# A change to a kernel

A Trainium2 kernel in Tile. Each change is traced through the code before it is run; then its result is given, and at the end why.

## The inputs

The reference program's inputs, by name, type and shape:

~~~text
L0_attn_x: float32 [16, 256, 128]
L0_attn_Wq: float32 [128, 128]
L0_attn_Wk: float32 [128, 128]
L0_attn_Wv: float32 [128, 128]
L0_attn_Wo: float32 [128, 128]
L0_ffn_Wr: float32 [8, 128]
L0_ffn_A: float32 [8, 64, 128]
L0_ffn_Bw: float32 [8, 128, 64]
L1_attn_Wq: float32 [128, 128]
L1_attn_Wk: float32 [128, 128]
L1_attn_Wv: float32 [128, 256]
L1_attn_Wg: float32 [128, 256]
L1_attn_Wo: float32 [256, 128]
L1_attn_gn_weight: float32 [64]
L1_ffn_Wqkv: float32 [6, 128, 3072]
L1_ffn_q_scale: float32 [6, 64]
L1_ffn_k_scale: float32 [6, 64]
L1_ffn_Wo: float32 [6, 1024, 128]
L1_ffn_ln_g: float32 [6, 128]
L1_ffn_ln_b: float32 [6, 128]
L1_ffn_W1: float32 [6, 128, 682]
L1_ffn_b1: float32 [6, 682]
L1_ffn_W2: float32 [6, 341, 128]
L1_ffn_b2: float32 [6, 128]
~~~

## The kernel

This version passes the check below. Parts that the changes do not touch are left out, as marked.

~~~python
import math
from contextlib import ExitStack
import numpy as np
import concourse.bass as bass
import concourse.tile as tile
from concourse import mybir
from concourse._compat import with_exitstack
F32 = mybir.dt.float32
AF = mybir.ActivationFunctionType
ALU = mybir.AluOpType
AX = mybir.AxisListType
P = 128
NSEQ, T, D = 16, 256, 128
NPAIR = NSEQ // 2
NEG = -1.0e30
EPS = 1e-5
H0, D0 = 16, 8
NE, RANK, TOPK = 8, 64, 2
H1, DK1, DV1 = 4, 32, 64
DEPTH, H2, D2, WIN = 6, 16, 64, 32
# ... lines 21 to 40 stand in the diff
    cs = np.concatenate([np.cos(f), np.cos(f)], 1)
    sn = np.concatenate([-np.sin(f), np.sin(f)], 1)
    for name, a in (("rcos", cs), ("rsin", sn)):
        two = np.stack([a * DK1**-0.5, a], 1)
        full = np.broadcast_to(two[:, :, None, :], (T, 2, H1, DK1))
        c[name] = full.reshape(2, P, -1).transpose(1, 0, 2).reshape(P, -1)
    gam = 1.0 - np.exp2(-5.0 - np.arange(H1))
    rows = []
    for g in gam:
        for kt in range(2):
            rel = np.arange(kt * P, T)[None, :] - (kt * P + i)[:, None]
# ... lines 52 to 66 stand in the diff
    before = (e[None, :] < e[:, None]).astype(np.float64).reshape(1, -1)
# ... lines 68 to 74 stand in the diff
    x_tok = a["x"].rearrange("(g s) (t p) d -> g p (s t) d", s=2, p=P)
    out_tok = out.rearrange("(g s) (t p) d -> g p (s t) d", s=2, p=P)
# ... lines 77 to 86 stand in the diff
    def evac(dst, src):
        flip[0] ^= 1
        if flip[0]:
            nc.scalar.copy(dst, src)
        else:
            nc.vector.tensor_copy(dst, src)
    def load_consts(pool, names, array):
        whole = pool.tile([P, sum(widths[n] for n in names)], F32, name=f"c_{names[0]}")
        nc.scalar.dma_start(out=whole, in_=array)
        got, at = {}, 0
        for n in names:
# ... lines 98 to 108 stand in the diff
    nc.gpsimd.memset(eps, EPS)
    def rstd_of(pool, var, n, name):
        sd = pool.tile([P, n], F32, tag="sd", name=f"sd_{name}")
        nc.scalar.activation(sd, var, AF.Sqrt, bias=eps)
        rs = pool.tile([P, n], F32, tag="rs", name=f"rs_{name}")
        nc.vector.reciprocal(rs, sd)
        return rs
    def layernorm(pool, src, name):
        st = pool.tile([P, 4, 6], F32, tag="ln_st", name=f"st_{name}")
        mv = pool.tile([P, 4, 2], F32, tag="ln_mv", name=f"mv_{name}")
        for k in range(4):
            nc.vector.bn_stats(st[:, k, :], src[:, k, :])
            nc.vector.bn_aggr(mv[:, k, :], st[:, k, :])
        rs = rstd_of(pool, mv[:, :, 1], 4, name)
        z = pool.tile([P, 4, D], F32, tag="ln_z", name=f"z_{name}")
        for k in range(4):
            nc.vector.tensor_scalar(
                z[:, k, :], src[:, k, :], mv[:, k, 0:1], rs[:, k : k + 1], ALU.subtract, ALU.mult
            )
        return z
    def transposed(z, name):
        ps = bank(ps_tr, f"tr_{name}")
        for k in range(4):
            nc.tensor.transpose(ps[:, k * P : (k + 1) * P], z[:, k, :], ident)
        return ps
    def first_attention(g, w, wk):
        z = layernorm(wk, xn[g], f"a{g}")
        zT = wk.tile([P, 512], F32, tag="zT", name=f"zTa{g}")
        evac(zT, transposed(z, f"a{g}"))
        qT = wk.tile([P, 4, 512], F32, tag="a_qT", name=f"qTa{g}")
        kT = wk.tile([P, 4, 512], F32, tag="a_kT", name=f"kTa{g}")
        for ch in range(4):
            ps = bank(ps_pj, f"paq{g}_{ch}")
            nc.tensor.matmul(ps, lhsT=w["wq"][:, ch, :], rhs=zT, start=True, stop=True)
            nc.scalar.mul(qT[:, ch, :], ps, 1.0 / math.sqrt(D0))
            ps = bank(ps_pj, f"pak{g}_{ch}")
            nc.tensor.matmul(ps, lhsT=w["wk"][:, ch, :], rhs=zT, start=True, stop=True)
            nc.vector.tensor_copy(kT[:, ch, :], ps)
        v = wk.tile([P, 4, D], F32, tag="a_v", name=f"va{g}")
        ps = bank(ps_pj, f"pav{g}")
        for k in range(4):
            nc.tensor.matmul(
                ps[:, k * P : (k + 1) * P], lhsT=zT[:, k * P : (k + 1) * P], rhs=w["wv"], start=True, stop=True
            )
        evac(v.rearrange("p k d -> p (k d)"), ps)
        on = wk.tile([P, 4, D], F32, tag="a_on", name=f"on{g}")
        for s in range(2):
            for tt in range(2):
                nk = (tt + 1) * P
                nh = 4 // (tt + 1)
                q0 = s * T + tt * P
                o = bank(ps_o, f"oa{g}_{s}{tt}")
                sums = wk.tile([P, H0], F32, tag="a_sum", name=f"sum{g}_{s}{tt}")
                steps = [(r, c0) for r in range(4) for c0 in range(0, 4, nh)]
                def scores(r, c0):
                    ps = bank(ps_s, f"sa{g}_{s}{tt}_{r}{c0}")[:, :512].rearrange("p (h k) -> p h k", h=nh)
                    rows = slice(32 * r, 32 * r + D0)
                    for n in range(nh):
                        nc.tensor.matmul(
                            ps[:, n, :],
                            lhsT=qT[rows, c0 + n, q0 : q0 + P],
                            rhs=kT[rows, c0 + n, s * T : s * T + nk],
                            start=True,
                            stop=True,
                        )
                    sm = wk.tile([P, 512], F32, tag="a_sm", bufs=3, name=f"sm{g}_{s}{tt}_{r}{c0}")
                    sm = sm.rearrange("p (h k) -> p h k", h=nh)
                    mask = w["mask0"][:, 0:P] if tt == 0 else w["mask0"][:, P : 3 * P]
                    nc.vector.tensor_tensor(sm, ps, mask[:, None, :].to_broadcast([P, nh, nk]), ALU.add)
                    mx = wk.tile([P, 4], F32, tag="a_mx", bufs=3, name=f"mx{g}_{s}{tt}_{r}{c0}")
                    nc.vector.tensor_reduce(mx[:, :nh], sm, AX.X, ALU.max, negate=True)
                    for n in range(nh):
                        h = 4 * (c0 + n) + r
                        nc.scalar.activation(
                            sm[:, n, :], sm[:, n, :], AF.Exp, bias=mx[:, n : n + 1], accum_out=sums[:, h : h + 1]
                        )
                    return sm
                def values(r, c0, sm):
                    pt = bank(ps_tr, f"pta{g}_{s}{tt}_{r}{c0}")
                    for n in range(nh):
                        for kt in range(tt + 1):
                            at = (n * (tt + 1) + kt) * P
                            nc.tensor.transpose(pt[:, at : at + P], sm[:, n, kt * P : (kt + 1) * P], ident)
                    pT = wk.tile([P, 512], F32, tag="a_pT", bufs=3, name=f"pT{g}_{s}{tt}_{r}{c0}")
                    evac(pT, pt)
                    for n in range(nh):
                        h = 4 * (c0 + n) + r
                        for kt in range(tt + 1):
                            at = (n * (tt + 1) + kt) * P
                            nc.tensor.matmul(
                                o[:, h * D0 : (h + 1) * D0],
                                lhsT=pT[:, at : at + P],
                                rhs=v[:, 2 * s + kt, h * D0 : (h + 1) * D0],
                                start=(kt == 0),
                                stop=(kt == tt),
                            )
                before = None
                for r, c0 in steps:
                    sm = scores(r, c0)
                    if before is not None:
                        values(*before)
                    before = (r, c0, sm)
                values(*before)
                rec = wk.tile([P, H0], F32, tag="a_rec", name=f"rec{g}_{s}{tt}")
                nc.vector.reciprocal(rec, sums)
                nc.vector.tensor_tensor(
                    on[:, 2 * s + tt, :].rearrange("p (h d) -> p h d", h=H0),
                    o[:, :D].rearrange("p (h d) -> p h d", h=H0),
                    rec[:, :, None].to_broadcast([P, H0, D0]),
                    ALU.mult,
                )
        oT = wk.tile([P, 512], F32, tag="zT", name=f"oTa{g}")
        evac(oT, transposed(on, f"oa{g}"))
        y = bank(ps_o, f"ya{g}")
        for k in range(4):
            nc.tensor.matmul(
                y[:, k * P : (k + 1) * P], lhsT=oT[:, k * P : (k + 1) * P], rhs=w["wo"], start=True, stop=True
            )
        xf = xn[g].rearrange("p k d -> p (k d)")
        nc.vector.tensor_tensor(xf, xf, y, ALU.add)
    def mixture(g, w, wk):
        z = layernorm(wk, xn[g], f"m{g}")
        zT = wk.tile([P, 512], F32, tag="zT", name=f"zTm{g}")
        evac(zT, transposed(z, f"m{g}"))
        def small(n, tag):
            return wk.tile([2, n], F32, tag=f"m_{tag}", name=f"{tag}{g}")
        pl = bank(ps_o, f"pl{g}")
        nc.tensor.matmul(pl[0:2, 0:NE], lhsT=zT[:, 0:512:T], rhs=w["wr"], start=True, stop=True)
        lg = small(NE, "lg")
        nc.vector.tensor_copy(lg, pl[0:2, 0:NE])
        mine = lg[:, :, None].to_broadcast([2, NE, NE])
        other = lg[:, None, :].to_broadcast([2, NE, NE])
# ... lines 241 to 245 left out
        nc.vector.tensor_tensor(eq, eq, w["before"][0:2, :], ALU.mult)
        nc.vector.tensor_tensor(gt, gt, eq, ALU.add)
        rank, chosen = small(NE, "rank"), small(NE, "chosen")
        nc.vector.tensor_reduce(rank, gt3, AX.X, ALU.add)
        nc.vector.tensor_scalar(chosen, rank, TOPK - 0.5, None, ALU.is_lt)
        mx, ex, sm = small(1, "mx"), small(NE, "ex"), small(1, "sm")
        nc.vector.tensor_reduce(mx, lg, AX.X, ALU.max, negate=True)
        nc.scalar.activation(ex, lg, AF.Exp, bias=mx)
        nc.vector.tensor_tensor(ex, ex, chosen, ALU.mult)
        nc.vector.tensor_reduce(sm, ex, AX.X, ALU.add)
        nc.vector.reciprocal(sm, sm)
        gate = small(NE, "gate")
        nc.vector.tensor_scalar(gate, ex, sm, None, ALU.mult)
        pg = bank(ps_o, f"pg{g}")
        nc.tensor.matmul(pg[0:NE, 0:2], lhsT=gate, rhs=ident[0:2, 0:2], start=True, stop=True)
        gT = wk.tile([NE, 2], F32, tag="m_gT", name=f"gT{g}")
        nc.vector.tensor_copy(gT, pg[0:NE, 0:2])
        pe = bank(ps_o, f"pe{g}")
        for ch in range(4):
# ... lines 265 to 274 left out
        for ch in range(4):
            ps = bank(ps_pj, f"pm{g}_{ch}")
            nc.tensor.matmul(ps, lhsT=w["wa"][:, ch * P : (ch + 1) * P], rhs=zT, start=True, stop=True)
            nc.scalar.mul(mid[:, ch, 0:T], ps[:, 0:T], gcol[:, 2 * ch : 2 * ch + 1])
            nc.vector.tensor_scalar(mid[:, ch, T:512], ps[:, T:512], gcol[:, 2 * ch + 1 : 2 * ch + 2], None, ALU.mult)
        y = bank(ps_o, f"ym{g}")
# ... lines 281 to 289 left out
        nc.gpsimd.tensor_tensor(xn[g], xn[g], z, ALU.add)
        xf = xn[g].rearrange("p k d -> p (k d)")
        nc.vector.tensor_tensor(xf, xf, y, ALU.add)
    def retention(g, w, wk):
        z = layernorm(wk, xn[g], f"r{g}")
        zT = wk.tile([P, 512], F32, tag="zT", name=f"zTr{g}")
        evac(zT, transposed(z, f"r{g}"))
        v = wk.tile([P, 4, 2 * D], F32, tag="r_v", name=f"vr{g}")
        gs = wk.tile([P, 4, 2 * D], F32, tag="r_g", name=f"gr{g}")
        for k in range(4):
            ps = bank(ps_pj, f"pvg{g}_{k}")
            nc.tensor.matmul(ps, lhsT=zT[:, k * P : (k + 1) * P], rhs=w["wvg"], start=True, stop=True)
            nc.vector.tensor_copy(v[:, k, :], ps[:, 0 : 2 * D])
            nc.scalar.activation(gs[:, k, :], ps[:, 2 * D : 4 * D], AF.Silu)
        oT = wk.tile([P, 2, 512], F32, tag="r_oT", name=f"oTr{g}")
        for s in range(2):
            ps = bank(ps_pj, f"pqk{g}_{s}")
            for tt in range(2):
                at = s * T + tt * P
                nc.tensor.matmul(
                    ps[:, tt * T : (tt + 1) * T], lhsT=zT[:, at : at + P], rhs=w["wqk"], start=True, stop=True
                )
            t1 = wk.tile([P, 512], F32, tag="r_t1", name=f"t1r{g}_{s}")
            t2 = wk.tile([P, 512], F32, tag="r_t2", name=f"t2r{g}_{s}")
            nc.vector.tensor_tensor(t1, ps, w["rcos"], ALU.mult)
            half = "p (n s d) -> p n s d"
            nc.vector.tensor_tensor(
                t2.rearrange(half, s=2, d=DK1 // 2),
                ps.rearrange(half, s=2, d=DK1 // 2)[:, :, ::-1, :],
                w["rsin"].rearrange(half, s=2, d=DK1 // 2),
                ALU.mult,
            )
            nc.gpsimd.tensor_tensor(t1, t1, t2, ALU.add)
            tr = transposed(t1.rearrange("p (k d) -> p k d", k=4), f"qk{g}_{s}")
            qk = wk.tile([P, 2, 2, P], F32, tag="r_qk", name=f"qk{g}_{s}")
            evac(qk.rearrange("p t k n -> p (t k n)"), tr)
            o = bank(ps_o, f"or{g}_{s}")
            attn = []
            for h in range(H1):
                sc = bank(ps_s, f"sr{g}_{s}_{h}")
                rows = slice(DK1 * h, DK1 * (h + 1))
                nc.tensor.matmul(sc[:, 0:T], lhsT=qk[rows, 0, 1, :], rhs=qk[rows, :, 0, :], start=True, stop=True)
                nc.tensor.matmul(
                    sc[:, T : T + P], lhsT=qk[rows, 1, 1, :], rhs=qk[rows, 1, 0, :], start=True, stop=True
                )
                at = wk.tile([P, T + P], F32, tag="r_at", bufs=6, name=f"at{g}_{s}_{h}")
                nc.vector.tensor_tensor(
                    at, sc[:, 0 : T + P], w["decay"][:, h * (T + P) : (h + 1) * (T + P)], ALU.mult
                )
                attn.append(at)
            for h in range(H1):
                for tt in range(2):
                    oh = o[:, tt * T + h * DV1 : tt * T + (h + 1) * DV1]
                    for kt in range(tt + 1):
                        cols = slice(T, T + P) if kt else slice(tt * P, (tt + 1) * P)
                        nc.tensor.matmul(
                            oh,
                            lhsT=attn[h][:, cols],
                            rhs=v[:, 2 * s + kt, h * DV1 : (h + 1) * DV1],
                            start=(kt == 0),
                            stop=(kt == tt),
                        )
            sq = wk.tile([P, 512], F32, tag="r_sq", name=f"sq{g}_{s}")
            nc.scalar.activation(sq, o, AF.Square)
            ms = wk.tile([P, 8], F32, tag="r_ms", name=f"ms{g}_{s}")
            nc.vector.tensor_reduce(ms, sq.rearrange("p (n d) -> p n d", d=DV1), AX.X, ALU.add)
            nc.vector.tensor_scalar(ms, ms, 1.0 / DV1, None, ALU.mult)
            rs = rstd_of(wk, ms, 8, f"r{g}_{s}")
            on = wk.tile([P, 4, P], F32, tag="r_on", name=f"onr{g}_{s}")
            nc.vector.tensor_tensor(
                on.rearrange("p a (n d) -> p (a n) d", d=DV1),
                o.rearrange("p (n d) -> p n d", d=DV1),
                rs[:, :, None].to_broadcast([P, 8, DV1]),
                ALU.mult,
            )
            onf = on.rearrange("p a d -> p (a d)")
            nc.gpsimd.tensor_tensor(onf, onf, gs[:, 2 * s : 2 * s + 2, :].rearrange("p k d -> p (k d)"), ALU.mult)
            tr = transposed(on, f"onr{g}_{s}")
            nc.scalar.mul(
                oT[:, :, s * T : (s + 1) * T].rearrange("p c (t n) -> p t c n", t=2),
# ... lines 370 to 372 left out
        y = bank(ps_o, f"yr{g}")
        for k in range(4):
            for ch in range(2):
                nc.tensor.matmul(
                    y[:, k * P : (k + 1) * P],
                    lhsT=oT[:, ch, k * P : (k + 1) * P],
                    rhs=w["wo1"][:, ch, :],
                    start=(ch == 0),
                    stop=(ch == 1),
                )
        xf = xn[g].rearrange("p k d -> p (k d)")
        nc.vector.tensor_tensor(xf, xf, y, ALU.add)
    xs = []
    for g in range(NPAIR):
        xt = xres.tile([P, 2, XW], F32, name=f"xs{g}")
        nc.gpsimd.memset(xt[:, :, 0 : WIN + 1], 0.0)
# ... lines 389 to 395 stand in the diff
            ("wk", [P, 4, P], a["wk0"].rearrange("m (c n) -> m c n", c=4)),
            ("wv", [P, P], a["wv0"]),
            ("wo", [P, P], a["wo0"]),
            ("wr", [P, NE], a["wr"]),
            ("wa", [P, NE * RANK], a["wa"]),
            ("wb", [P, 4, D], a["wb"].rearrange("(c p) h -> p c h", p=P)),
            ("wqk", [P, 2 * P], a["wqk1"]),
            ("wvg", [P, 4 * P], a["wvg1"]),
            ("wo1", [P, 2, D], a["wo1"].rearrange("(c p) n -> p c n", p=P)),
            ("gn", [P, 1], a["gn"]),
        ):
            w[name] = ew.tile(shape, F32, name=f"w_{name}")
            nc.scalar.dma_start(out=w[name], in_=src)
        for g in range(NPAIR):
            first_attention(g, w, wk)
            if g > 0:
                mixture(g - 1, w, wk)
            if g > 1:
                retention(g - 2, w, wk)
        mixture(NPAIR - 1, w, wk)
# ... lines 416 to 421 stand in the diff
                lo, hi = xs_halves(g, s)
                nc.scalar.copy(lo, ps[0:64, s * T : (s + 1) * T])
                nc.vector.tensor_copy(hi, ps[64:128, s * T : (s + 1) * T])
# ... lines 425 to 604 stand in the diff
            )
        for hf, dst in enumerate(xs_halves(g, s)):
            nc.vector.tensor_tensor(dst, dst, y[64 * hf : 64 * hf + 64, 0:T], ALU.add)
# ... lines 608 to 614 stand in the diff
        z = layernorm(s2, nat.rearrange("p (k d) -> p k d", k=4), f"f{l}_{g}")
        zT = s2.tile([P, 512], F32, tag="f_zT", bufs=1, name=f"fz{l}_{g}")
# ... lines 617 to 632 stand in the diff
        for hf in range(2):
            rows = slice(64 * hf, 64 * hf + 64)
            old = xs[g][rows, :, WIN + hf : WIN + hf + T]
            nc.vector.scalar_tensor_tensor(
                end[rows] if last else old,
                y[rows, :].rearrange("p (s t) -> p s t", s=2),
                vec[rows, 8:9],
                old,
                ALU.add,
                ALU.add,
# ... lines 643 to 651 stand in the diff
    for u, (l, q) in enumerate(units):
        if q == 0:
            load_rest(l, weights[l])
            if l + 1 < DEPTH:
                weights[l + 1] = load_layer(l + 1)
        now = ready
        if u + 1 < len(units):
            nl, nq = units[u + 1]
            ready = project(u + 1, weights[nl], nq)
        attend(u, weights[l], q, *now)
        if q % 2 == 1:
            feed_forward(l, weights[l], q // 2)
def kernel(**inputs):
    import concourse.bacc as _bacc
    from concourse.bass_utils import run_bass_kernel_spmd as _run
    f = {k: np.asarray(v) for k, v in inputs.items()}
    consts = _tables()
    widths = {k: v.shape[1] for k, v in consts.items()}
    def spread(wt):
        padded = np.zeros((D, 4, 4, 32), wt.dtype)
        padded[..., :D0] = wt.T.reshape(D, 4, 4, D0)
        return padded.reshape(D, 512)
    vecs = np.zeros((P, DEPTH, NVEC), np.float32)
    b1 = f["L1_ffn_b1"]
    for n, (f0, m) in enumerate(FFC):
        vecs[:m, :, n] = b1[:, f0 : f0 + m].T
# ... lines 678 to 683 stand in the diff
        "early": np.concatenate([consts[n] for n in _EARLY], 1),
        "wq0": spread(f["L0_attn_Wq"]),
        "wk0": spread(f["L0_attn_Wk"]),
        "wv0": f["L0_attn_Wv"].T,
        "wo0": f["L0_attn_Wo"].T,
        "wr": f["L0_ffn_Wr"].T,
        "wa": f["L0_ffn_A"].transpose(2, 0, 1).reshape(D, NE * RANK),
        "wb": f["L0_ffn_Bw"].transpose(0, 2, 1).reshape(NE * RANK, D),
        "wqk1": np.concatenate([f["L1_attn_Wq"], f["L1_attn_Wk"]], 1),
        "wvg1": np.concatenate([f["L1_attn_Wv"], f["L1_attn_Wg"]], 1),
# ... lines 694 to 702 stand in the diff
    nc = _bacc.Bacc("TRN2", target_bir_lowering=False, num_devices=1)
    sent, args = {}, {}
    for name, v in arrays.items():
        v = np.ascontiguousarray(v)
        sent[f"in_{name}_dram"] = v
        args[name] = nc.dram_tensor(f"in_{name}_dram", v.shape, mybir.dt.from_np(v.dtype), kind="ExternalInput").ap()
    out = nc.dram_tensor("out_0_dram", (NSEQ, T, D), F32, kind="ExternalOutput").ap()
    with tile.TileContext(nc) as tc:
        kernel_body(tc, args, widths, out)
    r = _run(nc, [sent], core_ids=[0])
    return r.results[0]["out_0_dram"]
~~~

## The check

Each version is built for the chip and then run in the instruction-level simulator with its race detector on. The run must end, and the outputs must be finite and agree with the reference within bounds. A version can fail by a data race, a semaphore race, a deadlock, NaN or inf, wrong values, a read of memory that it has not written, or a refusal by the build. The simulator fills memory that was never written with NaN and refuses most reads of bytes that still belong to an earlier tile. Tile gives a tile its slot at its first write; tiles of one tag take their slots in the order in which the code first writes them, while other ready work may be reordered; a deadlock over slots is found when the kernel is built.

## Change 1, to the kernel above

~~~diff
--- before.py
+++ after.py
@@ -21,20 +21,21 @@
 INNER = H2 * D2
 FF = int(D * 4 * 2 / 3)
 FFC = [(0, 128), (128, 128), (256, FF - 256)]
-KW = 64 + WIN
 XW = WIN + T + 1
 NVEC = 9
+NRING, NV = 9, 11
 def _tables():
     c = {}
     c["ident"] = np.eye(P)
     i = np.arange(P)
     diag = np.where(i[None, :] > i[:, None], NEG, 0.0)
     c["mask0"] = np.concatenate([diag, np.zeros((P, P)), diag], 1)
-    qi = i[:, None] % 64
-    col = np.arange(KW)[None, :]
+    qi = i[:, None] % WIN
+    col = np.arange(2 * WIN)[None, :]
     band = (col >= qi) & (col <= qi + WIN)
-    first = band & ((i[:, None] >= 64) | (col >= WIN))
-    c["band"] = np.where(np.stack([first, band], 1), 0.0, NEG).reshape(P, 2 * KW)
+    first = band & ((i[:, None] >= WIN) | (col >= WIN))
+    band = np.where(np.stack([first, band], 1), 0.0, NEG)
+    c["band"] = np.repeat(band[:, :, None, :], 4, 2).reshape(P, 512)
     t = np.arange(T, dtype=np.float64)
     inv = 1.0 / 10000.0 ** (np.arange(0, DK1, 2) / DK1)
     f = np.outer(t, inv)
@@ -52,15 +53,21 @@
             rows.append(np.where(rel >= 0, g ** np.maximum(rel, 0), 0.0))
     c["decay"] = np.concatenate(rows, 1)
     half = np.arange(0, D2, 2, dtype=np.float64)
-    f = t[:, None] * (1.0 / 10000.0 ** (half / D2))[None, :]
+    f = (1.0 / 10000.0 ** (half / D2))[:, None] * t[None, :]
     base = (half + 0.4 * D2) / (1.4 * D2)
-    sc = base[None, :] ** ((t - T // 2) / (WIN // 2))[:, None]
-    tabs = []
-    for s in (8.0 * sc, 1.0 / sc):
-        tabs.append(np.concatenate([np.cos(f) * s, np.cos(f) * s], 1))
-        tabs.append(np.concatenate([-np.sin(f) * s, np.sin(f) * s], 1))
-    tabs = np.stack(tabs).reshape(4, 2, P, D2)
-    c["rot2"] = tabs.transpose(2, 0, 1, 3).reshape(P, -1)
+    sc = base[:, None] ** ((t - T // 2) / (WIN // 2))[None, :]
+    both = np.stack([8.0 * sc, 1.0 / sc])
+    cos = np.stack([np.cos(f) * both, np.cos(f) * both], 1)
+    sin = np.stack([-np.sin(f) * both, np.sin(f) * both], 1)
+    tabs = np.stack([cos, sin]).transpose(3, 0, 1, 2, 4).reshape(WIN, -1)
+    c["rot2"] = np.tile(tabs, (4, 1))
+    e = np.arange(WIN)
+    head, blk = e // 8, e % 8
+    b8 = np.arange(8)
+    gather = (i[:, None, None] // WIN == head[None, None, :]) & (blk[None, None, :] == b8[None, :, None])
+    c["gather"] = gather.reshape(P, -1)
+    spread = (head[:, None, None] == i[None, None, :] // WIN) & (blk[:, None, None] == b8[None, :, None])
+    c["spread"] = np.tile(spread.reshape(WIN, -1), (4, 1))
     e = np.arange(NE)
     sel = (np.arange(NE * RANK)[None, :] // RANK) == e[:, None]
     c["expand"] = np.concatenate([sel, np.zeros((P - NE, NE * RANK))])
@@ -68,7 +75,7 @@
     c["before"] = np.broadcast_to(before, (P, NE * NE))
     return {k: np.ascontiguousarray(v, dtype=np.float32) for k, v in c.items()}
 _EARLY = ["mask0", "rcos", "rsin", "decay", "expand", "before"]
-_LATE = ["ident", "band", "rot2"]
+_LATE = ["ident", "band", "gather", "spread"]
 @with_exitstack
 def kernel_body(ctx: ExitStack, tc: tile.TileContext, a: dict, widths: dict, out: bass.AP):
     nc = tc.nc
@@ -77,10 +84,7 @@
     const = ctx.enter_context(tc.tile_pool(name="const", bufs=1))
     xres = ctx.enter_context(tc.tile_pool(name="xres", bufs=1))
     psum = dict(space=bass.MemoryType.PSUM)
-    ps_pj = ctx.enter_context(tc.tile_pool(name="ps_pj", bufs=2, **psum))
-    ps_s = ctx.enter_context(tc.tile_pool(name="ps_s", bufs=2, **psum))
-    ps_tr = ctx.enter_context(tc.tile_pool(name="ps_tr", bufs=2, **psum))
-    ps_o = ctx.enter_context(tc.tile_pool(name="ps_o", bufs=2, **psum))
+    dram = ctx.enter_context(tc.tile_pool(name="dram", bufs=1, space=bass.MemoryType.DRAM))
     def bank(pool, name):
         return pool.tile([P, 512], F32, tag=pool.name, name=name)
     flip = [0]
@@ -98,11 +102,6 @@
             got[n] = whole[:, at : at + widths[n]]
             at += widths[n]
         return got
-    xn = []
-    for g in range(NPAIR):
-        xt = xres.tile([P, 4, D], F32, name=f"xn{g}")
-        nc.sync.dma_start(out=xt, in_=x_tok[g])
-        xn.append(xt)
     c = load_consts(const, _LATE, a["late"])
     ident = c["ident"]
     eps = const.tile([P, 1], F32, name="eps")
@@ -389,7 +388,20 @@
         xs.append(xt)
     def xs_halves(g, s):
         return (xs[g][0:64, s, WIN : WIN + T], xs[g][64:128, s, WIN + 1 : WIN + 1 + T])
-    with tc.tile_pool(name="ew", bufs=1) as ew, tc.tile_pool(name="wk", bufs=2) as wk:
+    kept = [dram.tile([P, 4, D], F32, name=f"kept{g}") for g in range(NPAIR)]
+    xn = []
+    with ExitStack() as early:
+        xp = early.enter_context(tc.tile_pool(name="xp", bufs=1))
+        ew = early.enter_context(tc.tile_pool(name="ew", bufs=1))
+        wk = early.enter_context(tc.tile_pool(name="wk", bufs=2))
+        ps_pj = early.enter_context(tc.tile_pool(name="ps_pj", bufs=2, **psum))
+        ps_s = early.enter_context(tc.tile_pool(name="ps_s", bufs=2, **psum))
+        ps_tr = early.enter_context(tc.tile_pool(name="ps_tr", bufs=2, **psum))
+        ps_o = early.enter_context(tc.tile_pool(name="ps_o", bufs=2, **psum))
+        for g in range(NPAIR):
+            xt = xp.tile([P, 4, D], F32, name=f"xn{g}")
+            nc.sync.dma_start(out=xt, in_=x_tok[g])
+            xn.append(xt)
         w = load_consts(ew, _EARLY, a["early"])
         for name, shape, src in (
             ("wq", [P, 4, P], a["wq0"].rearrange("m (c n) -> m c n", c=4)),
@@ -416,6 +428,7 @@
         retention(NPAIR - 2, w, wk)
         retention(NPAIR - 1, w, wk)
         for g in range(NPAIR):
+            nc.sync.dma_start(out=kept[g], in_=xn[g])
             z = layernorm(wk, xn[g], f"s{g}")
             ps = transposed(z, f"s{g}")
             for s in range(2):
@@ -425,180 +438,176 @@
     lw = ctx.enter_context(tc.tile_pool(name="lw", bufs=2))
     kc = ctx.enter_context(tc.tile_pool(name="kc", bufs=1))
     s2 = ctx.enter_context(tc.tile_pool(name="s2", bufs=2))
+    ps_qk = ctx.enter_context(tc.tile_pool(name="ps_qk", bufs=1, **psum))
+    ps_s = ctx.enter_context(tc.tile_pool(name="ps_sc", bufs=1, **psum))
+    ps_m = ctx.enter_context(tc.tile_pool(name="ps_m", bufs=3, **psum))
+    ps_1 = ctx.enter_context(tc.tile_pool(name="ps_1", bufs=1, **psum))
+    ps_tr = ps_m
     vecs = kc.tile([P, DEPTH, NVEC], F32, name="vecs")
     nc.scalar.dma_start(out=vecs, in_=a["vecs"].rearrange("p (l n) -> p l n", l=DEPTH))
-    qks = kc.tile([P, 2, DEPTH, D2], F32, name="qks")
-    nc.scalar.dma_start(out=qks, in_=a["qks"].rearrange("k l d -> (k l d)").partition_broadcast(P))
-    kTs = []
-    for n in range(2):
-        kt = kc.tile([P, 8, WIN + T], F32, name=f"kT{n}")
-        nc.gpsimd.memset(kt[:, :, 0:WIN], 0.0)
-        kTs.append(kt)
-    rot2 = c["rot2"].rearrange("p (k t d) -> p k t d", k=4, t=2)
-    band = c["band"].rearrange("p (t k) -> p t k", t=2)
+    qks = kc.tile([P, DEPTH, 2, 2], F32, name="qks")
+    nc.scalar.dma_start(out=qks, in_=a["qks"].rearrange("p (l k h) -> p l k h", l=DEPTH, k=2))
+    ring = []
+    for n in range(NRING):
+        t = kc.tile([P, 2, 2, WIN + T], F32, name=f"qk{n}")
+        nc.gpsimd.memset(t[:, :, :, 0:WIN], 0.0)
+        ring.append(t)
+    band = c["band"]
+    gather = c["gather"].rearrange("p (b m) -> p b m", b=8)
+    spread = c["spread"].rearrange("p (b m) -> p b m", b=8)
     def load_layer(l):
         w = {
-            "qkv": lw.tile([P, 3 * INNER], F32, tag="qkv", name=f"wqkv{l}"),
-            "rot": lw.tile([P, 4, 2, D2], F32, tag="rot", name=f"rot{l}"),
+            "qk": lw.tile([P, 4, 2, 2, P], F32, tag="wqk", name=f"wqk{l}"),
+            "v": lw.tile([P, 2, 512], F32, tag="wv", name=f"wv{l}"),
+            "rot": lw.tile([P, 2, 2, 2, T], F32, tag="rot", name=f"rot{l}"),
         }
-        for k in range(3):
-            nc.sync.dma_start(
-                out=w["qkv"][:, k * INNER : (k + 1) * INNER], in_=a["wqkv"][l, :, k * INNER : (k + 1) * INNER]
-            )
+        nc.sync.dma_start(out=w["rot"], in_=a["rot2"].rearrange("p (a k h t) -> p a k h t", a=2, k=2, h=2))
+        flat = w["qk"].rearrange("p g k h n -> p (g k h n)")
         for k in range(2):
-            sc = qks[:, k, l, :]
-            nc.gpsimd.tensor_tensor(
-                w["rot"][:, 2 * k], rot2[:, 2 * k], sc[:, None, :].to_broadcast([P, 2, D2]), ALU.mult
-            )
+            nc.sync.dma_start(out=flat[:, k * INNER : (k + 1) * INNER], in_=a["wqk2"][l, :, k * INNER : (k + 1) * INNER])
+        nc.sync.dma_start(out=w["v"], in_=a["wv2"][l].rearrange("d (p n) -> d p n", p=2))
+        for k in range(2):
             for hf in range(2):
-                to = slice(32 * hf, 32 * hf + 32)
-                of = slice(32 - 32 * hf, 64 - 32 * hf)
-                nc.gpsimd.tensor_tensor(
-                    w["rot"][:, 2 * k + 1, :, to],
-                    rot2[:, 2 * k + 1, :, to],
-                    sc[:, None, of].to_broadcast([P, 2, 32]),
-                    ALU.mult,
-                )
+                for cs in range(2):
+                    tab = w["rot"][:, cs, k, hf, :]
+                    of = hf ^ cs
+                    nc.vector.tensor_scalar(tab, tab, qks[:, l, k, of : of + 1], None, ALU.mult)
         return w
     def load_rest(l, w):
         w["o"] = kc.tile([P, 8, D], F32, tag="wo", name=f"wo{l}")
         w["w1"] = kc.tile([P, 2 * FF], F32, tag="w1", name=f"w1_{l}")
         w["w2"] = kc.tile([P, 3, D], F32, tag="w2", name=f"w2_{l}")
-        nc.sync.dma_start(out=w["o"], in_=a["wo2"][l].rearrange("(c p) n -> p c n", p=P))
+        nc.sync.dma_start(out=w["o"], in_=a["wo2"][l].rearrange("p (c n) -> p c n", c=8))
         nc.sync.dma_start(out=w["w1"], in_=a["w1"][l])
         nc.sync.dma_start(out=w["w2"][:, 0:2, :], in_=a["w2"][l, 0:256].rearrange("(c p) n -> p c n", p=P))
         nc.sync.dma_start(out=w["w2"][0 : FF - 256, 2, :], in_=a["w2"][l, 256:FF])
     def project(u, w, q):
         g, s = q // 2, q % 2
-        ss = s2.tile([P, 2, 2 * H2], F32, tag="ss", name=f"ss{u}")
-        raw = []
-        for tt in range(2):
-            r = s2.tile([P, 2 * INNER], F32, tag="raw", name=f"raw{u}_{tt}")
-            raw.append(r)
-            cols = slice(WIN + tt * P, WIN + (tt + 1) * P)
-            for n in range(4):
-                k = n // 2
-                ps = bank(ps_pj, f"pq{u}_{tt}{n}")
+        xq = xs[g][:, s, WIN : WIN + T]
+        qk, sqs = [], []
+        for G in range(4):
+            ps = ps_qk.tile([P, 2, 2, T], F32, tag="qk", name=f"pqk{u}_{G}")
+            for k in range(2):
+                for hf in range(2):
+                    nc.tensor.matmul(ps[:, k, hf, :], lhsT=w["qk"][:, G, k, hf, :], rhs=xq, start=True, stop=True)
+            sq = s2.tile([P, 2, 2, T], F32, tag="sq", bufs=4, name=f"sq{u}_{G}")
+            nc.scalar.activation(sq, ps, AF.Square)
+            sqs.append(sq)
+            r = ring[(4 * u + G) % NRING]
+            to = r[:, :, :, WIN : WIN + T]
+            qk.append(r)
+            nc.vector.tensor_tensor(to, ps, w["rot"][:, 0], ALU.mult)
+            t2 = s2.tile([P, 2, 2, T], F32, tag="t2", name=f"t2_{u}_{G}")
+            for k in range(2):
+                nc.vector.tensor_tensor(t2[:, k], ps[:, k, ::-1, :], w["rot"][:, 1, k], ALU.mult)
+            nc.gpsimd.tensor_tensor(to, to, t2, ALU.add)
+        v = []
+        for b in range(8):
+            ps = bank(ps_m, f"pv{u}_{b}")
+            for p in range(2):
                 nc.tensor.matmul(
-                    ps, lhsT=xs[g][:, s, cols], rhs=w["qkv"][:, n * 512 : (n + 1) * 512], start=True, stop=True
-                )
-                sq = s2.tile([P, 512], F32, tag="sq", name=f"sq{u}_{tt}{n}")
-                nc.scalar.activation(sq, ps, AF.Square)
-                nc.vector.tensor_reduce(
-                    ss[:, tt, n * 8 : (n + 1) * 8], sq.rearrange("p (h d) -> p h d", d=D2), AX.X, ALU.add
-                )
-                t1 = s2.tile([P, 512], F32, tag="t1", name=f"t1_{u}_{tt}{n}")
-                t2 = s2.tile([P, 512], F32, tag="t2", name=f"t2_{u}_{tt}{n}")
-                nc.vector.tensor_tensor(
-                    t1.rearrange("p (h d) -> p h d", d=D2),
-                    ps.rearrange("p (h d) -> p h d", d=D2),
-                    w["rot"][:, 2 * k, tt, None, :].to_broadcast([P, 8, D2]),
-                    ALU.mult,
-                )
-                half = "p (h s d) -> p h s d"
-                nc.vector.tensor_tensor(
-                    t2.rearrange(half, s=2, d=32),
-                    ps.rearrange(half, s=2, d=32)[:, :, ::-1, :],
-                    w["rot"][:, 2 * k + 1, tt, :]
-                    .rearrange("p (s d) -> p s d", s=2)[:, None]
-                    .to_broadcast([P, 8, 2, 32]),
-                    ALU.mult,
-                )
-                nc.gpsimd.tensor_tensor(r[:, n * 512 : (n + 1) * 512], t1, t2, ALU.add)
-        v = s2.tile([KW, 4, INNER], F32, tag="v", name=f"v{u}")
-        for wi in range(4):
-            for n in range(2):
-                ps = bank(ps_pj, f"pv{u}_{wi}{n}")
-                nc.tensor.matmul(
-                    ps[0:KW, :],
-                    lhsT=xs[g][:, s, 64 * wi : 64 * wi + KW],
-                    rhs=w["qkv"][:, 2 * INNER + n * 512 : 2 * INNER + (n + 1) * 512],
+                    ps[64 * p : 64 * p + 64, :],
+                    lhsT=xs[g][:, s, WIN * b : WIN * b + 64],
+                    rhs=w["v"][:, p, :],
                     start=True,
                     stop=True,
                 )
-                evac(v[:, wi, n * 512 : (n + 1) * 512], ps[0:KW, :])
-        ssf = ss.rearrange("p t h -> p (t h)")
-        nc.vector.tensor_scalar(ssf, ssf, 1e-24, None, ALU.max)
-        nc.scalar.activation(ssf, ssf, AF.Sqrt)
-        nc.vector.reciprocal(ssf, ssf)
-        qT = s2.tile([P, 8, T], F32, tag="qT", name=f"qT{u}")
-        kT = kTs[u % 2]
-        for tt in range(2):
-            r3 = raw[tt].rearrange("p (h d) -> p h d", d=D2)
-            nc.gpsimd.tensor_tensor(r3, r3, ss[:, tt, :, None].to_broadcast([P, 2 * H2, D2]), ALU.mult)
-            for n in range(4):
-                ps = bank(ps_tr, f"tq{u}_{tt}{n}")
-                for ch in range(4):
-                    at = n * 512 + ch * P
-                    nc.tensor.transpose(ps[:, ch * P : (ch + 1) * P], raw[tt][:, at : at + P], ident)
-                c0 = 4 * (n % 2)
-                to = qT[:, c0 : c0 + 4, tt * P : (tt + 1) * P]
-                if n >= 2:
-                    to = kT[:, c0 : c0 + 4, WIN + tt * P : WIN + (tt + 1) * P]
-                evac(to, ps.rearrange("p (c n) -> p c n", c=4))
-        return qT, kT, v
-    def attend(u, w, q, qT, kT, v):
+            vt = s2.tile([P, 8, D2], F32, tag="v", bufs=NV, name=f"v{u}_{b}")
+            nc.scalar.copy(vt.rearrange("p j d -> p (j d)"), ps)
+            v.append(vt)
+        nr = bank(ps_1, f"nr{u}")[:, 0:64]
+        for b in range(8):
+            for hf in range(2):
+                for G in range(4):
+                    nc.tensor.matmul(
+                        nr[32 * G : 32 * G + 32, :],
+                        lhsT=gather[:, b, :],
+                        rhs=sqs[G][:, :, hf, WIN * b : WIN * b + WIN],
+                        start=(b == 0 and hf == 0),
+                        stop=(b == 7 and hf == 1),
+                    )
+        rn = s2.tile([P, 64], F32, tag="rn", name=f"rn{u}")
+        nc.vector.tensor_scalar(rn, nr, 1e-24, None, ALU.max)
+        nc.scalar.activation(rn, rn, AF.Sqrt)
+        nc.vector.reciprocal(rn, rn)
+        for G in range(4):
+            ps = bank(ps_m, f"bc{u}_{G}").rearrange("p (k t) -> p k t", k=2)
+            for b in range(8):
+                nc.tensor.matmul(
+                    ps[:, :, WIN * b : WIN * b + WIN],
+                    lhsT=spread[32 * G : 32 * G + 32, b, :],
+                    rhs=rn[32 * G : 32 * G + 32, :],
+                    start=True,
+                    stop=True,
+                )
+            bc = s2.tile([P, 2, T], F32, tag="bc", name=f"bc{u}_{G}")
+            nc.scalar.copy(bc, ps)
+            for hf in range(2):
+                to = qk[G][:, :, hf, WIN : WIN + T]
+                nc.gpsimd.tensor_tensor(to, to, bc, ALU.mult)
+        return qk, v
+    def attend(u, w, q, qk, v):
         g, s = q // 2, q % 2
         oT = s2.tile([P, 8, T], F32, tag="oT", bufs=1, name=f"oT{u}")
-        def scores(tt, j, p):
-            ps = bank(ps_s, f"s{u}_{tt}{j}{p}")[:, 0 : 4 * KW].rearrange("p (c k) -> p c k", c=4)
-            rows = slice(64 * p, 64 * p + 64)
-            for ch in range(4):
-                for hf in range(2):
-                    q0 = tt * P + hf * 64
-                    nc.tensor.matmul(
-                        ps[64 * hf : 64 * hf + 64, ch, :],
-                        lhsT=qT[rows, 4 * j + ch, q0 : q0 + 64],
-                        rhs=kT[rows, 4 * j + ch, q0 : q0 + KW],
-                        start=True,
-                        stop=True,
-                    )
-            sm = s2.tile([P, 4, KW], F32, tag="sm", bufs=3, name=f"sm{u}_{tt}{j}{p}")
-            nc.vector.tensor_tensor(sm, ps, band[:, tt, None, :].to_broadcast([P, 4, KW]), ALU.add)
-            mx = s2.tile([P, 4], F32, tag="mx", bufs=3, name=f"mx{u}_{tt}{j}{p}")
-            nc.vector.tensor_reduce(mx, sm, AX.X, ALU.max, negate=True)
-            su = s2.tile([P, 4], F32, tag="su", bufs=3, name=f"su{u}_{tt}{j}{p}")
-            for ch in range(4):
-                nc.scalar.activation(
-                    sm[:, ch, :], sm[:, ch, :], AF.Exp, bias=mx[:, ch : ch + 1], accum_out=su[:, ch : ch + 1]
-                )
+        def scores(hu):
+            ps = ps_s.tile([P, 2, 2, 4, 2 * WIN], F32, tag="s", name=f"s{u}_{hu}")
+            for tt in range(2):
+                for G in range(4):
+                    for hf in range(2):
+                        for b in range(4):
+                            for r2 in range(2):
+                                rows = slice(32 * (2 * hu + r2), 32 * (2 * hu + r2) + 32)
+                                at = WIN * (4 * tt + b)
+                                nc.tensor.matmul(
+                                    ps[32 * b : 32 * b + 32, r2, tt, G, :],
+                                    lhsT=qk[G][rows, 0, hf, WIN + at : 2 * WIN + at],
+                                    rhs=qk[G][rows, 1, hf, at : at + 2 * WIN],
+                                    start=(hf == 0),
+                                    stop=(hf == 1),
+                                )
+            sm = s2.tile([P, 2, 512], F32, tag="sm", name=f"sm{u}_{hu}")
+            nc.vector.tensor_tensor(
+                sm, ps.rearrange("p r t g c -> p r (t g c)"), band[:, None, :].to_broadcast([P, 2, 512]), ALU.add
+            )
+            s3 = sm.rearrange("p r (h c) -> p (r h) c", c=2 * WIN)
+            mx = s2.tile([P, 16], F32, tag="mx", name=f"mx{u}_{hu}")
+            nc.vector.tensor_reduce(mx, s3, AX.X, ALU.max)
+            nc.gpsimd.tensor_tensor(s3, s3, mx[:, :, None].to_broadcast([P, 16, 2 * WIN]), ALU.subtract)
+            smf = sm.rearrange("p r c -> p (r c)")
+            nc.scalar.activation(smf, smf, AF.Exp)
+            su = s2.tile([P, 16], F32, tag="su", name=f"su{u}_{hu}")
+            nc.vector.tensor_reduce(su, s3, AX.X, ALU.add)
             nc.vector.reciprocal(su, su)
-            nc.gpsimd.tensor_tensor(sm, sm, su[:, :, None].to_broadcast([P, 4, KW]), ALU.mult)
+            nc.gpsimd.tensor_tensor(s3, s3, su[:, :, None].to_broadcast([P, 16, 2 * WIN]), ALU.mult)
             return sm
-        def turn(tt, j, p, sm):
-            pt = bank(ps_tr, f"pt{u}_{tt}{j}{p}")
-            for ch in range(4):
-                nc.tensor.transpose(pt[0:KW, ch * P : (ch + 1) * P], sm[:, ch, :], ident)
-            pT = s2.tile([KW, 512], F32, tag="pT", name=f"pT{u}_{tt}{j}{p}")
-            evac(pT, pt[0:KW, :])
-            return pT
-        def values(tt, j, pTs):
-            o = bank(ps_o, f"o{u}_{tt}{j}")
-            for p in range(2):
-                for ch in range(4):
-                    h = 2 * (4 * j + ch) + p
-                    for hf in range(2):
-                        at = ch * P + hf * 64
-                        nc.tensor.matmul(
-                            o[64 * p : 64 * p + 64, at : at + 64],
-                            lhsT=v[:, 2 * tt + hf, h * D2 : (h + 1) * D2],
-                            rhs=pTs[p][:, at : at + 64],
-                            start=True,
-                            stop=True,
-                        )
-            evac(oT[:, 4 * j : 4 * j + 4, tt * P : (tt + 1) * P], o.rearrange("p (c n) -> p c n", c=4))
-        steps = [(tt, j, p) for tt in range(2) for j in range(2) for p in range(2)]
-        sms, pTs = {}, {}
-        for n in range(len(steps) + 3):
-            if n < len(steps):
-                sms[n] = scores(*steps[n])
-            if 0 <= n - 2 < len(steps):
-                m = n - 2
-                pTs[m] = turn(*steps[m], sms.pop(m))
-            m = n - 3
-            if m >= 0 and m % 2 == 1:
-                values(*steps[m][:2], (pTs.pop(m - 1), pTs.pop(m)))
-        y = bank(ps_o, f"y{u}")
+        def values(hu, sm):
+            for tt in range(2):
+                pt = bank(ps_m, f"pt{u}_{hu}{tt}")
+                for j in range(4):
+                    at = tt * 256 + (j % 2) * P
+                    nc.tensor.transpose(pt[:, j * P : (j + 1) * P], sm[:, j // 2, at : at + P], ident)
+                pT = s2.tile([P, 512], F32, tag="pT", name=f"pT{u}_{hu}{tt}")
+                nc.scalar.copy(pT, pt)
+                o = bank(ps_m, f"o{u}_{hu}{tt}")
+                for j in range(4):
+                    for b in range(4):
+                        for p in range(2):
+                            rows = slice(64 * p, 64 * p + 64)
+                            at = j * P + WIN * b
+                            nc.tensor.matmul(
+                                o[rows, at : at + WIN],
+                                lhsT=v[4 * tt + b][rows, 4 * hu + j, :],
+                                rhs=pT[rows, at : at + WIN],
+                                start=True,
+                                stop=True,
+                            )
+                nc.scalar.copy(
+                    oT[:, 4 * hu : 4 * hu + 4, tt * P : (tt + 1) * P], o.rearrange("p (c n) -> p c n", c=4)
+                )
+        sms = [scores(hu) for hu in range(2)]
+        for hu in range(2):
+            values(hu, sms[hu])
+        y = bank(ps_1, f"y{u}")
         for ch in range(8):
             nc.tensor.matmul(
                 y[:, 0:T], lhsT=w["o"][:, ch, :], rhs=oT[:, ch, :], start=(ch == 0), stop=(ch == 7)
@@ -608,7 +617,7 @@
     def feed_forward(l, w, g):
         vec = vecs[:, l, :]
         last = l == DEPTH - 1
-        nat = bank(ps_s, f"fn{l}_{g}")
+        nat = bank(ps_m, f"fn{l}_{g}")
         for k in range(4):
             cols = slice(WIN + (k % 2) * P, WIN + (k % 2 + 1) * P)
             nc.tensor.transpose(nat[:, k * P : (k + 1) * P], xs[g][:, k // 2, cols], ident)
@@ -617,16 +626,16 @@
         nc.scalar.activation(zT, transposed(z, f"f{l}_{g}"), AF.Identity, bias=vec[:, 7:8], scale=vec[:, 6:7])
         hT = s2.tile([P, 3, 512], F32, tag="f_h", bufs=1, name=f"fh{l}_{g}")
         for n, (f0, m) in enumerate(FFC):
-            pg = bank(ps_pj, f"fg{l}_{g}{n}")
+            pg = bank(ps_m, f"fg{l}_{g}{n}")
             nc.tensor.matmul(pg[0:m, :], lhsT=w["w1"][:, FF + f0 : FF + f0 + m], rhs=zT, start=True, stop=True)
             gl = s2.tile([P, 512], F32, tag="f_gl", name=f"fgl{l}_{g}{n}")
             nc.scalar.activation(gl[0:m, :], pg[0:m, :], AF.Gelu, bias=vec[0:m, 3 + n : 4 + n])
-            pa = bank(ps_pj, f"fa{l}_{g}{n}")
+            pa = bank(ps_m, f"fa{l}_{g}{n}")
             nc.tensor.matmul(pa[0:m, :], lhsT=w["w1"][:, f0 : f0 + m], rhs=zT, start=True, stop=True)
             nc.vector.scalar_tensor_tensor(
                 hT[0:m, n, :], pa[0:m, :], vec[0:m, n : n + 1], gl[0:m, :], ALU.add, ALU.mult
             )
-        y = bank(ps_o, f"fy{l}_{g}")
+        y = bank(ps_1, f"fy{l}_{g}")
         for n, (_, m) in enumerate(FFC):
             nc.tensor.matmul(y, lhsT=w["w2"][0:m, n, :], rhs=hT[0:m, n, :], start=(n == 0), stop=(n == 2))
         end = s2.tile([P, 2, T], F32, tag="f_end", bufs=1, name=f"end{g}") if last else None
@@ -643,9 +652,11 @@
             )
         if last:
             ps = transposed(end.rearrange("p s (t n) -> p (s t) n", n=P), f"e{g}")
-            xf = xn[g].rearrange("p k d -> p (k d)")
-            nc.vector.tensor_tensor(xf, xf, ps, ALU.add)
-            nc.sync.dma_start(out=out_tok[g], in_=xn[g])
+            res = s2.tile([P, 4, D], F32, tag="f_res", bufs=1, name=f"res{g}")
+            nc.sync.dma_start(out=res, in_=kept[g])
+            rf = res.rearrange("p k d -> p (k d)")
+            nc.vector.tensor_tensor(rf, rf, ps, ALU.add)
+            nc.sync.dma_start(out=out_tok[g], in_=res)
     weights = {0: load_layer(0)}
     units = [(l, q) for l in range(DEPTH) for q in range(NSEQ)]
     ready = project(0, weights[0], 0)
@@ -678,6 +689,15 @@
         vecs[:m, :, 3 + n] = b1[:, FF + f0 : FF + f0 + m].T
     for n, name in ((6, "ln_g"), (7, "ln_b"), (8, "b2")):
         vecs[:, :, n] = f[f"L1_ffn_{name}"].T
+    qkv = f["L1_ffn_Wqkv"]
+    wqk2 = qkv[:, :, : 2 * INNER].reshape(DEPTH, D, 2, 4, 4, 2, WIN).transpose(0, 1, 3, 2, 5, 4, 6)
+    wqk2 = wqk2.reshape(DEPTH, D, 2 * INNER)
+    wv2 = qkv[:, :, 2 * INNER :].reshape(DEPTH, D, 2, 2, 4, D2).transpose(0, 1, 3, 4, 2, 5)
+    wv2 = wv2.reshape(DEPTH, D, INNER)
+    wo2 = f["L1_ffn_Wo"].reshape(DEPTH, 2, 2, 4, D2, D).transpose(0, 2, 4, 3, 1, 5)
+    wo2 = wo2.reshape(DEPTH, P, 8 * D)
+    qks = np.stack([f["L1_ffn_q_scale"], f["L1_ffn_k_scale"]]).reshape(2, DEPTH, 2, WIN)
+    qks = np.tile(qks.transpose(3, 1, 0, 2).reshape(WIN, -1), (4, 1))
     arrays = {
         "x": f["L0_attn_x"],
         "late": np.concatenate([consts[n] for n in _LATE], 1),
@@ -694,9 +714,11 @@
         "wo1": f["L1_attn_Wo"],
         "gn": np.concatenate([f["L1_attn_gn_weight"]] * 2)[:, None],
         "vecs": vecs.reshape(P, -1),
-        "qks": np.stack([f["L1_ffn_q_scale"], f["L1_ffn_k_scale"]]),
-        "wqkv": f["L1_ffn_Wqkv"],
-        "wo2": f["L1_ffn_Wo"],
+        "rot2": consts["rot2"],
+        "qks": qks,
+        "wqk2": wqk2,
+        "wv2": wv2,
+        "wo2": wo2,
         "w1": f["L1_ffn_W1"],
         "w2": f["L1_ffn_W2"],
     }
~~~

### Trace

1. Hunks in order.
 - Tables: `NRING, NV = 9, 11`; 32-wide `band`; transposed `rot2`; new `gather` and `spread`.
 - `_LATE` is now ident, band, gather, spread.
 - The PSUM pools leave the top level; a `dram` pool arrives.
 - The `xn` load moves into the early block, in pool `xp`.
 - The early block becomes an ExitStack holding xp, ew, wk and four PSUM pools of 2 banks; `kept[g]` is written in DRAM.
 - Late pools: `ps_qk` 1, `ps_sc` 1, `ps_m` 3, `ps_1` 1. A ring of 9 static q/k tiles, new weight layouts, and `project` and `attend` rewritten, with v as eight tiles per unit under tag "v", `bufs=NV`.
 - `feed_forward` moves to ps_m and ps_1; the residual is reloaded from `kept`.
 - Host arrays are re-laid out.

2. Tables. `f` is (32,256), `both` (2,32,256), `cos` and `sin` (2,2,32,256), and `tabs` becomes (32,2048), tiled to 128 rows. This matches `"p (a k h t)"` with 2·2·2·256. `gather` is (128,8,32), so 256 columns. `spread` is (32,8,128), so 1024 columns, tiled to 128 rows. `band` is (128,2,4,64), so 512 columns. Every late view divides evenly.

3. PSUM count. `[P, 2, 2, T]` is 1024 fp32, 4 KiB, two banks. The score tile `[P, 2, 2, 4, 64]` is also two banks. 2 + 2 + 3 + 1 = 8. The early pools hold 8 and leave with the ExitStack. `ps_tr = ps_m` serves the late `transposed`. The count closes.

4. SBUF, late phase, in bytes padded to 32.
 - const: 1920·4 = 7680, plus 32, is 7712.
 - xres: 8·2336 = 18688.
 - lw: 2·(8192+4096+8192) = 40960.
 - kc: 224+96+9·4608+4096+2752+1536 = 50176.
 - s2: sq 16384, t2 8192, v 11·2048 = 22528, rn 512, bc 4096, oT 8192, sm 8192, mx and su 256, pT 4096, layernorm and rstd 4480, f_zT 2048, f_h 6144, f_gl 4096, f_end 2048, f_res 2048; together 93312.
 
 The total is 210848. The Trainium skill's SBUF page gives about 208 KiB usable, 212992 bytes. 2144 bytes remain, so it fits if that approximate figure is exact. This also shows why `NV` is not 16: two units' worth of v, 16 tiles, would add 10240 bytes.

5. Ring reuse. Unit u writes `ring[(4 * u + G) % NRING]`. u=0 takes 0 to 3, u=1 takes 4 to 7, u=2 takes 8, 0, 1, 2. `project(2)` is written after `attend(0)`, so its overwrite is an ordinary write after read. While units u and u+1 are both live, 8 of 9 tiles are used. The zeroed columns 0 to 31 are never overwritten, since `to = r[:, :, :, WIN : WIN + T]`. Static tiles need no new slot when they are rewritten, so this closes.

6. Accumulation flags in `scores`. Could a `start` at one group clear another's bits? `r2` picks the bank (2·4·64 = 512 fp32 each) and `b` picks the quadrant. For a fixed (tt, G), hf=0 starts each bank × quadrant once and hf=1 adds to it before the next G starts. By the Trainium skill's PSUM page the zero region is bank × quadrant, so no open group is cleared. The two row groups r2=0 and 1 go to different banks. In `nr`, each G has its own quadrant and its start is only at b=0, hf=0. Closed.

7. Row tiles in `values`. p=0 and p=1 read rows 0–63 and 64–127 and write partitions 0–63 and 64–127 of one bank. These are different quadrants; the skill records the collision between row tiles for one bank × quadrant. No fault follows here.

8. Operands of `project`. `lhsT=xs[g][:, s, WIN * b : WIN * b + 64]` ends at 288 for b=7, inside 289. The GpSimd operations touch only SBUF. The `bc` matmul writes a (2,32) view from a 64-wide rhs; the element counts agree. The builder does not also want equal ranks: in `retention` of the passing kernel `rhs=qk[rows, :, 0, :]` has one dimension more than `sc[:, 0:T]`.

9. `kept[g]` is written by `nc.sync.dma_start(out=kept[g], in_=xn[g])` before layer 0 and read only when `last`. Both accesses are of a pool tile, so the order is tracked.

10. Slots of tag "v". The driver runs `ready = project(0, ...)`; then at u=0 it runs `ready = project(u + 1, ...)` before `attend(u, weights[l], q, *now)`. Each project makes eight v tiles: `vt = s2.tile([P, 8, D2], F32, tag="v", bufs=NV, ...)`. Unit 0 takes 8 slots. Unit 1 takes slots 9, 10 and 11 for b=0, 1, 2. Its b=3 tile is the twelfth and needs a v tile of unit 0 to be released.

11. Who releases `v0_0`? Its only readers are the `values` matmuls of `attend(0)`, `lhsT=v[4 * tt + b][rows, 4 * hu + j, :]`, with tt=0, b=0, for hu=0 and again hu=1. The release therefore needs the `o0_10` matmuls to be done. Can these be moved ahead of the blocked copy `nc.scalar.copy(vt..., ps)`? Tile may reorder ready work, so the question is what those matmuls need.

12. They need `pT`, copied from `pt = bank(ps_m, ...)`, and `o = bank(ps_m, ...)`. Both are tiles of tag "ps_m", which has 3 slots. In code order the ps_m tiles run: `pv0_0..7`, `bc0_0..3`, then `pv1_0..7`, `bc1_0..3`, then `pt0_00`, `o0_00`, and so on. First writes of one tag keep that order, so `pt0_00` gets its slot only after `pv1_7` and `bc1_3` have been written.

13. The state by hand. `pv1_0`, `pv1_1` and `pv1_2` are copied into v slots 9 to 11 and freed. `pv1_3`, `pv1_4` and `pv1_5` are then written by matmuls and take all three ps_m slots. The only reader of `pv1_3` is the copy into `v1_3`, which waits for a v slot; the copies of `pv1_4` and `pv1_5` come later in the same tag's order. `pv1_6` waits for a ps_m slot, and `pt0_00` stands behind it.

14. Does any other path break the circle? `scores` of attend(0) uses `ps_sc`, `sm`, `mx` and `su`, and can go ahead for both hu, but it reads no v. No other pool is offered for `pt` or `o`. `feed_forward` frees no v. No schedule that keeps tag order gives `pt0_00` a bank before `v1_3` has a slot. The cycle is: `v1_3` slot → `v0_*` release → `o0_*` matmuls → `pt0_00` bank → `pv1_6` bank → `pv1_3` release → `v1_3` write.

15. The remaining pools. `sq` has 4 bufs and 4 tiles per unit, released by `nr` in the same project. `ps_qk` is drained by Square and two vector reads. `rn`, `bc` and `oT` have their readers before the next writer of the tag. None adds a cycle.

16. Weighing. Data layouts, PSUM flags and the ring hold; the SBUF total fits by about 2 KiB. The v/ps_m cycle is present at the first overlap, unit 1 against unit 0, on every schedule that keeps tag order. Eleven v slots would serve only if unit 0's values could start before unit 1's remaining projections, and the shared ps_m order forbids that. The forecast is a slot deadlock reported when the kernel is built.

Verdict before the run: it deadlocks (chance of passing: 5 in 100).

### Result

The version deadlocked.

~~~text
DeadlockException: Deadlock detected!
Tile wo1_18872 (needed by I-18875, InstDMACopy from kernel.py::480) is waiting for a slot of tag 'wo' of pool 'kc' (bufs=1); all of that tag's slots are held by wo0_7770.
Tile w1_1_18873 (needed by I-18876, InstDMACopy from kernel.py::481) is waiting for a slot of tag 'w1' of pool 'kc' (bufs=1); all of that tag's slots are held by w1_0_7771.
Tile w2_1_18874 (needed by I-18877, InstDMACopy from kernel.py::482) is waiting for a slot of tag 'w2' of pool 'kc' (bufs=1); all of that tag's slots are held by w2_0_7772.
Tile rot2_18881 (needed by I-18882, InstDMACopy from kernel.py::464) is waiting for a slot of tag 'rot' of pool 'lw' (bufs=2); all of that tag's slots are held by rot0_7548, rot1_7779.
Tile wqk2_18879 (needed by I-18883, InstDMACopy from kernel.py::467) is waiting for a slot of tag 'wqk' of pool 'lw' (bufs=2); all of that tag's slots are held by wqk0_7546, wqk1_7777.
Tile wv2_18880 (needed by I-18885, InstDMACopy from kernel.py::468) is waiting for a slot of tag 'wv' of pool 'lw' (bufs=2); all of that tag's slots are held by wv0_7547, wv1_7778.
Tile res1_66073 (needed by I-66074, InstDMACopy from kernel.py::656) is waiting for a slot of tag 'f_res' of pool 's2' (bufs=1); all of that tag's slots are held by res0_64678.
Tile v1_3_7858 (needed by I-7859, InstTensorCopy from kernel.py::516) is waiting for a slot of tag 'v' of pool 's2' (bufs=11); all of that tag's slots are held by v0_0_7612, v0_1_7617, v0_2_7622, v0_3_7627, v0_4_7632, v0_5_7637, v0_6_7642, v0_7_7647, v1_0_7843, v1_1_7848, v1_2_7853.
Tile pv1_6_7870 (needed by I-7871, InstMatmult from kernel.py::508) is waiting for a slot of tag 'ps_m' of pool 'ps_m' (bufs=3); all of that tag's slots are held by pv1_3_7855, pv1_4_7860, pv1_5_7865.
Tile pqk3_1_9189 (needed by I-9190, InstMatmult from kernel.py::492) is waiting for a slot of tag 'qk' of pool 'ps_qk' (bufs=1); all of that tag's slots are held by pqk3_0_9177.
[cut]
~~~

## Trying a fix

Steps 10 to 14 found this fault: `v1_3` lacks one of 11 v slots while `pv1_3`, `pv1_4` and `pv1_5` fill `ps_m`. The cut message confirms both. Writing each unit's v in its own `attend` puts it after the preceding unit's values, without more SBUF.

~~~diff
--- before.py
+++ after.py
@@ -502,18 +502,4 @@
                 nc.vector.tensor_tensor(t2[:, k], ps[:, k, ::-1, :], w["rot"][:, 1, k], ALU.mult)
             nc.gpsimd.tensor_tensor(to, to, t2, ALU.add)
-        v = []
-        for b in range(8):
-            ps = bank(ps_m, f"pv{u}_{b}")
-            for p in range(2):
-                nc.tensor.matmul(
-                    ps[64 * p : 64 * p + 64, :],
-                    lhsT=xs[g][:, s, WIN * b : WIN * b + 64],
-                    rhs=w["v"][:, p, :],
-                    start=True,
-                    stop=True,
-                )
-            vt = s2.tile([P, 8, D2], F32, tag="v", bufs=NV, name=f"v{u}_{b}")
-            nc.scalar.copy(vt.rearrange("p j d -> p (j d)"), ps)
-            v.append(vt)
         nr = bank(ps_1, f"nr{u}")[:, 0:64]
         for b in range(8):
@@ -546,7 +532,21 @@
                 to = qk[G][:, :, hf, WIN : WIN + T]
                 nc.gpsimd.tensor_tensor(to, to, bc, ALU.mult)
-        return qk, v
-    def attend(u, w, q, qk, v):
+        return qk
+    def attend(u, w, q, qk):
         g, s = q // 2, q % 2
+        v = []
+        for b in range(8):
+            ps = bank(ps_m, f"pv{u}_{b}")
+            for p in range(2):
+                nc.tensor.matmul(
+                    ps[64 * p : 64 * p + 64, :],
+                    lhsT=xs[g][:, s, WIN * b : WIN * b + 64],
+                    rhs=w["v"][:, p, :],
+                    start=True,
+                    stop=True,
+                )
+            vt = s2.tile([P, 8, D2], F32, tag="v", bufs=NV, name=f"v{u}_{b}")
+            nc.scalar.copy(vt.rearrange("p j d -> p (j d)"), ps)
+            v.append(vt)
         oT = s2.tile([P, 8, T], F32, tag="oT", bufs=1, name=f"oT{u}")
         def scores(hu):
@@ -670,5 +670,5 @@
             nl, nq = units[u + 1]
             ready = project(u + 1, weights[nl], nq)
-        attend(u, weights[l], q, *now)
+        attend(u, weights[l], q, now)
         if q % 2 == 1:
             feed_forward(l, weights[l], q // 2)
~~~

In code order only eight v tiles are now live at once, and the `pt` and `o` banks that release them precede the next unit's `pv` banks. Between `project(u)` and the moved block nothing writes unit u's part of `xs`, so v keeps its values. SBUF and PSUM totals stay the same. Projection of q and k still precedes the preceding attention. What remains is a numerical or race fault that the build's refusal hid. Chance of passing: 84 in 100.

The patched version passed the check.

The run confirms that moving the v block cures the fault: the refusal is gone and the values agree, in the simulator and not on a chip. The patch gives up writing a unit's v projection ahead of the preceding `attend`; the q and k projection keeps its lead. The printed driver is another place: `project(u + 1, ...)` after `attend` would also remove the cycle, at the price of that lead.

## Why change 1 failed

The deciding rule is the check's own: tiles of one tag are first written in code order, so a consumer's bank cannot pass a producer's bank that is still waiting. Before the change, v was one tile per unit in `s2` with `bufs=2`, which held two units. Its projections took banks from `ps_pj`, while `pt` and `o` took theirs from `ps_tr` and `ps_o`.

On a chip. The build stops while the instructions are being ordered, so no program exists and nothing reaches a chip.

The trace in hindsight. Steps 10 to 14 decided it, and they hold. `pt0_00` standing behind `pv1_6` is not in the printed part of the message and follows from the code order.

The sum in step 4 recounts to 210848 from the printed tile shapes. The build stopped at slots, not at space, and the patched version leaves that sum unchanged. The patched version keeps the `bc` matmul of step 8, so the build and simulator accept that line. Step 15 counts two vector reads of a `ps_qk` tile; the code issues three, one into `to` and one into `t2` for each `k`, which leaves its slot argument as it was.

To carry over. When tiles of the next unit are produced ahead of the current unit's consumers, count both units' tiles against `bufs`, and check whether the consumers need a later slot of a tag that the blocked producers already fill.
